# A change to a kernel

A Trainium2 kernel in Tile. Each change is traced through the code before it is run; then its result is given, and at the end why.

## The inputs

From the reference program:

~~~python
kernel_name = 'mk_adj_resnorm_d1_adj_64_67bb22'
def setup_inputs(seed: int = 0):
    np.random.seed(seed)
    _w = jnp.asarray
    def _rec_inputs():
        import jax
        import jax.numpy as jnp
        _gk = jax.random.key(seed)
        x = -0.000929 + 1 * jax.random.normal(jax.random.fold_in(_gk, 1), (8, 2048, 64), jnp.float32)
        _w = (1.0 + jnp.arange(2048, dtype=jnp.float32)) ** -0.5
        _w = _w / _w.mean()
        _pij = jnp.clip(0.00390625 * _w[:, None] * _w[None, :], 0.0, 1.0)
        _a = jax.random.uniform(jax.random.fold_in(_gk, 2), (2048, 2048)) < _pij
        adj = _a.astype(jnp.int32)
        return x, adj
    x, adj = _rec_inputs()
    def _L0_gnn_setup():
        import jax, jax.numpy as jnp
        import numpy as np
        NEG = -1e+16
        LN_EPS = 1e-05
        def _gat_layer(h, mask, b):
            scores = jnp.einsum('...nd,...md->...nm', h, h)
            scores = jnp.where(mask, scores, NEG)
            attn = jax.nn.softmax(scores, axis=-1)
            return jnp.einsum('...nm,...md->...nd', attn, h) + b
        key = jax.random.key(seed)
        ks = jax.random.split(key, 6)
        B, N, C, H, D = (8, 2048, 64, 4, 64)
        x = jax.random.normal(ks[0], (B, N, C), dtype=jnp.float32)
        graph = jax.random.randint(ks[1], (N, N), 0, 2, dtype=jnp.int32)
        bnd_h = float(np.sqrt(6.0 / (C + D)))
        Wh = jax.random.uniform(ks[2], (H, D, C), jnp.float32, -bnd_h, bnd_h)
        bh = jnp.zeros((H, D), jnp.float32)
        bnd_o = float(np.sqrt(6.0 / (H * D + D)))
        Wo = jax.random.uniform(ks[3], (D, H * D), jnp.float32, -bnd_o, bnd_o)
        bo = jnp.zeros((D,), jnp.float32)
        gamma = jnp.ones((D,), jnp.float32)
        beta = jnp.zeros((D,), jnp.float32)
        return {'x': x, 'graph': graph, 'Wh': Wh, 'bh': bh, 'Wo': Wo, 'bo': bo, 'gamma': gamma, 'beta': beta}
    _L0_gnn_all = _L0_gnn_setup()
    _L0_gnn_in = {k: v for k, v in _L0_gnn_all.items() if k in ('Wh', 'bh', 'Wo', 'bo', 'gamma', 'beta', )}
    del _L0_gnn_all
    return {
        "x": x,
        "adj": adj,
        "L0_gnn_Wh": _L0_gnn_in["Wh"],
        "L0_gnn_bh": _L0_gnn_in["bh"],
        "L0_gnn_Wo": _L0_gnn_in["Wo"],
        "L0_gnn_bo": _L0_gnn_in["bo"],
        "L0_gnn_gamma": _L0_gnn_in["gamma"],
        "L0_gnn_beta": _L0_gnn_in["beta"],
    }
~~~

## The kernel

This version passes the check below. Parts that the changes do not touch are left out, as marked.

~~~python
from contextlib import ExitStack
import math
import concourse.bass as bass
import concourse.tile as tile
from concourse import mybir
from concourse.masks import make_identity
from concourse._compat import with_exitstack
F32 = mybir.dt.float32
I32 = mybir.dt.int32
BF16 = mybir.dt.bfloat16
U8 = mybir.dt.uint8
U16 = mybir.dt.uint16
AF = mybir.ActivationFunctionType
OP = mybir.AluOpType
# ... lines 15 to 19 left out
HUB = 56
SET = 12
# ... lines 22 to 26 left out
def general_kernel(ctx: ExitStack, tc: tile.TileContext, x, adj, Wh, bh, Wo, bo, gamma, beta, out):
    nc = tc.nc
    B, N, C = x.shape
    H, D, _ = Wh.shape
    P = 128
    NB = N // P
    GI = 2
    GR = GI * P
    NG = NB // GI
    HP = H // 2
    HALF = N // 2
    const = ctx.enter_context(tc.tile_pool(name="const", bufs=1))
    big = ctx.enter_context(tc.tile_pool(name="big", bufs=1))
    epool = ctx.enter_context(tc.tile_pool(name="epool", bufs=4 * GI))
    work = ctx.enter_context(tc.tile_pool(name="work", bufs=1))
    small = ctx.enter_context(tc.tile_pool(name="small", bufs=8))
    psum = ctx.enter_context(tc.tile_pool(name="psum", bufs=2, space=bass.MemoryType.PSUM))
    def slot(dtype, name):
        return epool.tile([P, N], dtype, tag="e", name=name)
# ... lines 46 to 48 left out
    def evacuate(dst, src):
        turn[0] += 1
        if turn[0] % 2:
            nc.scalar.copy(dst, src)
        else:
            nc.vector.tensor_copy(dst, src)
# ... lines 55 to 65 left out
    def load_x(bp):
        st = slot(F32, f"x{bp}").rearrange("p (c b d) -> p c b d", b=2, d=C)
        for b2 in range(2):
            nc.sync.dma_start(out=st[:, :, b2, :], in_=x[2 * bp + b2].rearrange("(c p) d -> p c d", p=P))
        return st
    def transpose_x(bp, st):
        xT[bp] = big.tile([P, N], F32, tag="xT", name=f"xT{bp}", bufs=2)
        for c in range(N // 512):
            p = bank(f"px{bp}_{c}")
# ... lines 75 to 78 left out
    x0 = load_x(0)
# ... lines 80 to 97 left out
    hNs = [big.tile([P, NB, 3, D], F32, name=f"hN{k}") for k in range(2)]
    h2N = big.tile([P, NB, 3, D], F32, name="h2N")
    h2T = big.tile([P, N], F32, name="h2T")
# ... lines 101 to 103 left out
    def load_mask(r):
        st = slot(I32, f"adj{r}")
        nc.sync.dma_start(out=st, in_=adj[r * P:(r + 1) * P, :])
        diag = st[:, r * P:(r + 1) * P]
        nc.vector.tensor_tensor(diag, diag, ident, OP.add)
        bias[r] = const.tile([P, N], BF16, name=f"bias{r}")
        nc.gpsimd.tensor_scalar(bias[r], st, 0.0, NEG, OP.is_le, OP.mult)
    class Unit:
# ... lines 112 to 115 left out
        def prepare(self):
# ... lines 117 to 121 left out
            n, rows = self.n, slice(self.b2 * C, (self.b2 + 1) * C)
            w = whT[rows, self.hp * P:(self.hp + 1) * P]
            xt = xT[self.bp]
            self.hT = big.tile([P, N], F32, tag="hT", name=f"hT{n}")
            for c in range(N // 512):
                p = bank(f"ph{n}_{c}")
# ... lines 128 to 130 left out
            for c in range(NB // 4):
                p = bank(f"pn{n}_{c}")
# ... lines 133 to 139 left out
        def scores(self, g, step):
# ... lines 141 to 143 left out
            if half == 0:
                if r not in bias:
                    load_mask(r)
                for j in range(2):
                    self.E[g, i, j] = (slot(F32, f"e{n}_{g}_{i}_{j}"),
                                       small.tile([P, 2], F32, tag="mx", name=f"mx{n}_{g}_{i}_{j}"))
            ps = [psum.tile([P, HALF], F32, tag="s", name=f"s{n}_{g}_{step}_{j}") for j in range(2)]
            for c in range(HALF // 512):
                for j in range(2):
                    rows = slice(j * D, (j + 1) * D)
# ... lines 154 to 156 left out
            cols = slice(half * HALF, (half + 1) * HALF)
            for j in range(2):
                e, mx = self.E[g, i, j]
                nc.vector.tensor_tensor_reduce(
                    out=e[:, cols], in0=ps[j], in1=bias[r][:, cols], scale=-1.0,
                    scalar=mx[:, 0:1] if half else FMAX, op0=OP.add, op1=OP.min,
# ... lines 163 to 165 left out
        def values(self, g, between):
            n = self.n
            O = [psum.tile([P, GR], F32, tag=f"o{j}", name=f"o{n}_{g}_{j}", bufs=1) for j in range(2)]
            def turned(m):
                p = bank(f"pt{n}_{g}_{m}")
# ... lines 171 to 174 left out
                t = work.tile([P, 512], F32, tag="et", name=f"et{n}_{g}_{m}", bufs=2)
                if m % 8 in (1, 4, 7):
                    nc.vector.tensor_copy(t, p)
                else:
                    nc.scalar.copy(t, p)
                return t
            t = None
            for m in range(NB):
# ... lines 183 to 186 left out
                ahead = turned(m + 1) if m + 1 < NB else None
                for j in range(2):
                    nc.tensor.matmul(O[j], self.hN[:, m, j:j + 2, :].rearrange("p a d -> p (a d)"),
                                     t[:, j * GR:(j + 1) * GR], start=(m == 0), stop=(m == NB - 1))
# ... lines 191 to 194 left out
            lo, hi = slice(0, D), slice(D, 2 * D)
            rz = work.tile([P, GR], F32, tag="rz", name=f"rz{n}_{g}")
            z = work.tile([P, GR], F32, tag="z", name=f"z{n}_{g}")
# ... lines 198 to 202 left out
            nc.vector.tensor_scalar(z, z, b, None, OP.add)
            nc.vector.scalar_tensor_tensor(z, z, SLOPE, z, OP.mult, OP.max)
            return lambda: self.finish(g, z) if self.second else self.project(g, z)
        def project(self, g, z):
            p = bank(f"pp{self.n}_{g}")
            w = woT[:, self.hp, :]
            rows = slice(self.b2 * D, (self.b2 + 1) * D)
# ... lines 210 to 222 left out
        def finish(self, g, z):
            n, K = self.n, 2 * GI
            p = bank(f"pf{n}_{g}")
# ... lines 226 to 230 left out
            y = work.tile([P, K, D], F32, tag="y", name=f"y{n}_{g}", bufs=2)
            def norm(src, tag):
                st = small.tile([P, 4, K], F32, tag="st", name=f"st{n}_{g}_{tag}", bufs=2)
                sq = work.tile([P, K, D], F32, tag="rz", name=f"sq{n}_{g}_{tag}")
                nc.vector.tensor_reduce(st[:, 0, :], src, AX.X, OP.add)
                nc.vector.tensor_scalar(st[:, 0, :], st[:, 0, :], 1.0 / D, None, OP.mult)
                nc.vector.tensor_tensor(y, src, st[:, 0, :].unsqueeze(2).to_broadcast([P, K, D]), OP.subtract)
                nc.vector.tensor_mul(sq, y, y)
                nc.vector.tensor_reduce(st[:, 1, :], sq, AX.X, OP.add)
                nc.vector.tensor_scalar(st[:, 2, :], st[:, 1, :], 1.0 / D, EPS, OP.mult, OP.add)
# ... lines 241 to 258 left out
    todo = [(u, g) for u in units for g in range(NG)]
    started = False
    rest = None
    xst = None
    for k, (u, g) in enumerate(todo):
        if not started:
            if rest is not None:
                rest()
                rest = None
# ... lines 268 to 271 left out
        v, gv = todo[k + 1] if k + 1 < len(todo) else (None, 0)
# ... lines 273 to 275 left out
        if u.second and u.bp + 1 < B // 2:
            if g == NG - 5:
                xst = load_x(u.bp + 1)
            if g == NG - 3:
                transpose_x(u.bp + 1, xst)
        def between(s):
            nonlocal rest
            if started:
                v.scores(gv, s)
            if s == 1 and rest is not None:
                rest()
                rest = None
        rest = u.values(g, between)
    rest()
@with_exitstack
def fast_kernel(ctx: ExitStack, tc: tile.TileContext, x, adj, Wh, bh, Wo, bo, gamma, beta, out, flag):
    nc = tc.nc
    B, N, C = x.shape
    H, D, _ = Wh.shape
    P = 128
    NB = N // P
    Q = B // 2
    HP = H // 2
    K1 = D + 1
    PW = 2 * K1
    ROW = Q * PW
    PO = 2 * (D + 1)
    NS = (N - HUB) // SET
    NG = NS // 2
    M = SET * H
    GM = 2 * Q * SET
    SEG, KEEP = 8, 32
    FIRST = 60
    NR = (NS + FIRST - 1) // FIRST
    S10 = 10
    HALFN = N // 2
    NHB = (NS + S10 - 1) // S10
    assert NS * SET == N - HUB and NG * 2 == NS and HUB % 4 == 0 and NS % 2 == 0
    const = ctx.enter_context(tc.tile_pool(name="const", bufs=1))
# ... lines 315 to 321 stand in the diff
    def two(name, tag="s", **kw):
        return psum.tile([P, 2, 512], F32, tag=tag, name=name, **kw)
    def half(k):
        return slice(k * 64, (k + 1) * 64)
    def rows_tile(name):
        return rowp.tile([P, Q, PW], F32, tag="rows", name=name)
    def sums(p):
        return slice(p * K1, (p + 1) * K1)
    nc.scalar.preload_act_table_set("natural_log_exp_and_others")
    ident = const.tile([P, P], F32, name="ident")
    make_identity(nc, ident)
    identb = const.tile([P, P], BF16, name="identb")
    nc.vector.tensor_copy(identb, ident)
    share = [const.tile([P, n], F32, name=f"share{k}") for k, n in enumerate([HALFN, HALFN, HALFN, 512, 512, 2 * 456])]
    wnat = share[3][:, :H * C].rearrange("p (h c) -> p h c", h=H)
    whT = early.tile([P, H * D], F32, name="whT")
    gram = early.tile([P, H, P], F32, name="gram")
    wos = share[3][:D, H * C:H * C + H * D]
    woT = early.tile([P, HP, D], F32, name="woT")
    bhp = early.tile([P, HP], F32, name="bhp")
    bob = early.tile([P, 2, D], F32, name="bob")
    gam = const.tile([P, D], F32, name="gam")
    bet = const.tile([P, D], F32, name="bet")
    table1 = dram.tile([N, ROW], F32, name="table1")
    table2 = dram.tile([N, ROW], F32, name="table2")
    NV = (NS + 7) // 8
    rall = const.tile([P, NG + 2, 8], F32, name="rall")
    rall2 = const.tile([P, NV + 1, 8], F32, name="rall2")
    xT = early.tile([P, Q, N], F32, name="xT")
    own = const.tile([P, Q, NS * SET], F32, name="own")
    ownh = const.tile([P, 2, 2 * HUB], F32, name="ownh")
    keysi = const.tile([P, NS], I32, name="keysi")
    index = const.tile([P, NS], I32, name="index")
    mask = const.tile([P, NS, M], U8, name="mask")
    maskh = const.tile([P, NB, HUB * H], U8, name="maskh")
    maskt = const.tile([P, NHB, HUB], U8, name="maskt")
    es = [early.tile([P, 912], F32, name=f"e{k}") for k in range(2)]
    rowts = [early.tile([P, PW], F32, name=f"rowt{k}") for k in range(4)]
    over = const.tile([P, 12], F32, name="over")
    shifts = const.tile([P, 3], F32, name="shifts")
    ones = const.tile([P, 1], F32, name="ones")
    bits = const.tile([P, SET], I32, name="bits")
# ... lines 364 to 372 stand in the diff
    NCH = HALFN
    in_round = [min(FIRST, NS - FIRST * r) for r in range(NR)]
    pieces = [(r, t, m) for r in range(NR) for t in range((in_round[r] + S10 - 1) // S10) for m in range(2)]
    load_x(0)
    hubraw = [early.tile([HUB, NCH], I32, tag="raw", name=f"hubraw{k}", bufs=3) for k in range(2)]
    for k in range(2):
        nc.sync.dma_start(out=hubraw[k], in_=adj[0:HUB, k * NCH:(k + 1) * NCH])
    for r in range(2):
        nc.sync.dma_start(out=wnat[half(r)], in_=Wh.rearrange("h d c -> d h c"))
    nc.sync.dma_start(out=wos, in_=Wo)
    load_x(1)
    with nc.allow_non_contiguous_dma(reason="a few hundred bytes of parameters"):
        nc.gpsimd.dma_start(out=bhp, in_=bh.rearrange("(q e) d -> (e d) q", e=2))
    for k in range(2):
        nc.gpsimd.dma_start(out=bob[:, k, :], in_=bo.partition_broadcast(P))
    nc.gpsimd.dma_start(out=gam, in_=gamma.partition_broadcast(P))
    nc.gpsimd.dma_start(out=bet, in_=beta.partition_broadcast(P))
    nc.gpsimd.memset(shifts[:, 0:1], -SHIFT1)
# ... lines 391 to 404 stand in the diff
            for r in range(2):
                w = wnat[half(r), h, :]
                nc.tensor.matmul(pw[half(r), r, h * D:(h + 1) * D], w, w, start=True, stop=True)
                nc.tensor.matmul(pw[half(r), r, (H + h) * D:(H + h + 1) * D], w, ident[half(r), half(r)],
                                 start=True, stop=True)
        for r in range(2):
            nc.vector.tensor_copy(gram[half(r), :, half(r)], pw[half(r), r, :H * D].rearrange("c (h e) -> c h e", h=H))
            nc.scalar.copy(whT[half(r), :], pw[half(r), r, H * D:])
        po = two("po")
        for hp in range(HP):
            nc.tensor.matmul(po[:, 0, hp * D:(hp + 1) * D], wos[:, hp * P:(hp + 1) * P], ident[:D, :D], start=True, stop=True)
# ... lines 416 to 419 left out
    def leaky(cat, n, name):
        z = work.tile([P, HP, 2, n], F32, tag="z", name=name, bufs=3)
        for hp in range(HP):
            nc.scalar.activation(z[:, hp], cat[:, :, hp * n:(hp + 1) * n], AF.Identity, bias=bhp[:, hp:hp + 1], scale=1.0)
        return z
    def leak(z):
        f = z.rearrange("p q s n -> p (q s n)")
        nc.vector.scalar_tensor_tensor(f, f, SLOPE, f, OP.mult, OP.max)
    def project(ot, cat, n):
        for hp in range(HP):
            for s in range(2):
                for j in range(2):
                    h = 2 * hp + j
                    nc.tensor.matmul(cat[half(j), s, hp * n:(hp + 1) * n], whT[half(s), h * D:(h + 1) * D],
                                     ot[half(s), h, :], start=True, stop=True)
    spare = own.bitcast(BF16).rearrange("p q n -> p (q n)")
    hubm = spare[:HUB, :N]
    hubs = spare[:HUB, N:N + NS * SET]
# ... lines 438 to 443 left out
    def hub_mask():
        pm = two("pm")
        for m in range(NB):
            nc.tensor.matmul(pm[:, m // 8, (m % 8) * HUB:(m % 8 + 1) * HUB], hubm[:, m * P:(m + 1) * P],
                             identb[:HUB, :HUB], start=True, stop=True)
        for k in range(2):
            nc.vector.tensor_scalar(
                maskh[:, k * 8:(k + 1) * 8, :].rearrange("p m (n h) -> p (m n) h", h=H),
                pm[:, k, :8 * HUB].unsqueeze(2).to_broadcast([P, 8 * HUB, H]), 0.0, 255.0, OP.is_equal, OP.mult)
    def hub_sets(b):
        return b * S10, min(S10, NS - b * S10)
    def hub_by_sets(c):
        k = slice(c * SET // 4, (c + 1) * SET // 4)
        nc.scalar.copy(hubs.rearrange("n (s k) -> n s k", k=SET)[:, :, k],
                       hubm[:, HUB:].rearrange("n (k s) -> n s k", s=NS)[:, :, k])
    def hub_mask_sets():
        pm = two("pms")
# ... lines 461 to 465 left out
        for b0, n in ((0, 9), (9, NHB - 10), (NHB - 1, 1)):
            np_ = hub_sets(b0)[1] * SET
            nc.vector.tensor_scalar(maskt[:np_, b0:b0 + n, :].rearrange("p b n -> p (b n)"),
                                    pm[:np_, b0 // 9, b0 % 9 * HUB:(b0 % 9 + n) * HUB], 0.0, 255.0, OP.is_equal, OP.mult)
    yh = share[5][:, :4 * HUB * H].rearrange("p (t n) -> p t n", t=2)
    def hub_columns():
        py = two("pyh")
# ... lines 473 to 478 left out
    def turn_x(i):
        tp = two(f"px{i}")
        turn(tp[:, 0, :], xrow[i])
        nc.scalar.copy(xT[:, :, i * P:(i + 1) * P], tp[:, 0, :].rearrange("c (q n) -> c q n", q=Q))
    def hub_scores(i, t):
        sp = two(f"sh{i}_{t}")
# ... lines 485 to 495 left out
    hubo = [two(f"oh{t}", "o") for t in range(2)]
    def hub_values(i, t):
        for v in range(2):
            for k in range(2):
                for p in range(2):
                    for u in range(2):
                        c0 = (2 * p + k) * HW + (2 * v + u) * HV
                        nc.tensor.matmul(hubo[t][half(u), v, k * PO + p * K1:k * PO + (p + 1) * K1], es[t][:, c0:c0 + 64],
                                         xrow[i][:, 2 * t + k, sums(p)], start=(i == 0 and k == 0 and p == 0),
                                         stop=(i == NB - 1), skip_group_check=True)
    def hub_end(t):
        op = hubo[t][:, :, :2 * PO].rearrange("a v (k c) -> a v k c", k=2)
        r = rall[:, NG + t, :].rearrange("a (v k p) -> a v k p", v=2, k=2)
        osb = keys[0][:, t * 512:(t + 1) * 512].rearrange("p (v k c) -> p v k c", v=2, k=2)
        nc.vector.reciprocal(r, op[:, :, :, 0:PO:PO - 1])
        nc.vector.tensor_tensor(osb.rearrange("a v k (p c) -> a v k p c", p=2),
                                op[:, :, :, 1:1 + 2 * D].rearrange("a v k (p c) -> a v k p c", p=2),
                                r.unsqueeze(4).to_broadcast([P, 2, 2, 2, D]), OP.mult)
        hub_osb[t] = osb
    def hub_later(t, new):
        n = 2 * HUB
        osb = hub_osb[t]
        def turn_back():
# ... lines 519 to 522 left out
            ot = held["oth", t] = work.tile([P, H, n], F32, tag="ot", name=f"otbh{t}")
            nc.scalar.copy(ot.rearrange("c h (w n) -> c h w n", w=8),
                           pt.rearrange("c (w n) -> c w n", w=8)[:, :, :HV].rearrange("c w (n h) -> c h w n", h=H))
        def through_heads():
            cat = new(f"cath{t}", "C")
            project(held.pop(("oth", t)), cat, n)
            z = held["zh", t] = leaky(cat, n, f"zh{t}")
            leak(z)
        def to_table():
            z = held.pop(("zh", t))
# ... lines 533 to 540 left out
            nc.vector.tensor_tensor(r[:n, 1:1 + P], ph[:n, 1, :P], bob[:n].rearrange("n p d -> n (p d)"), OP.add)
            dst = table2[:HUB, :].rearrange("n (q c) -> q n c", q=Q)
            for k in range(2):
                nc.sync.dma_start(out=dst[2 * t + k], in_=r[k * HUB:(k + 1) * HUB])
        return [turn_back, through_heads, to_table]
    hub_osb = {}
    keys = share[:2]
    cand = share[4][:, :SEG * KEEP]
    best = share[4][:, SEG * KEEP:SEG * KEEP + P]
    ahead = {}
    byset = adj[HUB:, :].rearrange("(k s) m -> k s m", s=NS)
    def load_adj(r, t, m):
# ... lines 553 to 555 left out
        raw = early.tile([120, NCH], I32, tag="raw", name=f"raw{r}_{t}_{m}", bufs=3)
        nc.sync.dma_start(out=raw[:np_], in_=byset[:, s0:s0 + ns, m * NCH:(m + 1) * NCH])
        if m == 0:
            ahead[r, t] = early.tile([120, 2, HALFN + 80], BF16, tag="a", name=f"a{r}_{t}", bufs=5)
# ... lines 560 to 563 left out
        if m == 1:
            c0 = (HUB + s0) // 2
            for h in range(2):
                d = a[:np_, h, c0:c0 + NS // 2 * SET].rearrange("p (k c) -> p k c", k=SET)[:, :, :ns // 2]
                nc.gpsimd.affine_select(out=d, in_=d, pattern=[[-ns, SET], [-2, ns // 2]], base=-h,
                                        channel_multiplier=1, compare_op=OP.not_equal, fill=1.0)
    def powers_of(ns, g):
        return powers[:ns * SET, g * 32:(g + 1) * 32] if ns == S10 else powers6[:ns * SET, g, :]
    last = NS % S10
    powers6 = early.tile([120, 3, 32], BF16, name="powers6")
    if last:
        nc.gpsimd.memset(powers6, 0.0)
    def make_powers6():
        g = in_round[NR - 1] // S10 % 3
# ... lines 578 to 589 stand in the diff
        pk = new(f"pk{r}_{t3}")
        for h in range(2):
            c = (2 * t3 + h) * 32
# ... lines 593 to 602 stand in the diff
        todo = []
        if r == 0:
            nc.gpsimd.memset(cand, 0.0)
        def top(src, dst, last):
            def job():
                nc.vector.max(out=dst, in_=src)
                if not last:
                    nc.vector.match_replace(out=src, in_to_replace=dst, in_values=src, imm_value=-1.0)
            return job
        for j in range(ns):
            for i in range(KEEP // 8):
                k = j * KEEP + i * 8
                todo.append(top(kv[:, j, :], cand[:, k:k + 8], i == KEEP // 8 - 1))
# ... lines 616 to 619 left out
        todo.append(merge)
        for i in range(P // 8):
            todo.append(top(cand, best[:, i * 8:(i + 1) * 8], i == P // 8 - 1))
# ... lines 623 to 625 left out
        def slots():
            nc.vector.tensor_copy(over[:, 2 * r + 1:2 * r + 2], best[:, P - 1:P])
            pb = two(f"pb{r}")[:, 0, :] if r == 0 else bank[0]
# ... lines 629 to 631 left out
            t = work.tile([P, 14, SET], I32, tag="member", name=f"spare{r}").rearrange("p s k -> p (s k)")
            nc.vector.tensor_scalar(index[:, s0:s0 + n_r], keysi[:, s0:s0 + n_r], N - 1, None, OP.bitwise_and)
            nc.vector.tensor_scalar(t[:, :n_r], keysi[:, s0:s0 + n_r], float(N), float(N), OP.is_lt, OP.mult)
            nc.vector.tensor_tensor(index[:, s0:s0 + n_r], index[:, s0:s0 + n_r], t[:, :n_r], OP.add)
        slots.turns = True
        todo.append(slots)
        def members(a, b):
            def job():
                w = b - a
                t = work.tile([P, 14, SET], I32, tag="member", name=f"member{a}")
                nc.vector.tensor_tensor(t[:, :w], keysi[:, a:b].unsqueeze(2).to_broadcast([P, w, SET]),
                                        bits.unsqueeze(1).to_broadcast([P, w, SET]), OP.bitwise_and)
                nc.vector.tensor_scalar(mask[:, a:b, :].rearrange("p s (k h) -> p (s k) h", h=H),
                                        t[:, :w].rearrange("p s k -> p (s k)").unsqueeze(2).to_broadcast([P, w * SET, H]),
                                        0.0, 255.0, OP.is_equal, OP.mult)
# ... lines 647 to 652 stand in the diff
    LEAD = 9
    RING = 4 * LEAD
    def gather(table, s, layer, new):
        t = rows[layer, s] = new(f"g{layer}_{s}")
        bound = {} if layer == 2 and s < RING else dict(bounds_check=N - 1, oob_is_err=False)
        nc.gpsimd.indirect_dma_start(out=t.rearrange("n q c -> n (q c)"), out_offset=None, in_=table,
                                     in_offset=bass.IndirectOffsetOnAxis(ap=index[:, s:s + 1], axis=0), **bound)
    def own_rows(m):
        w = min(4, NS - 4 * m)
        t = held["x", m] = work.tile([P, 2 * GM], F32, tag="xo", name=f"xo{m}", bufs=2)
        src = xT[:, :, HUB:].rearrange("c q (k s) -> c s q k", s=NS)[:, 4 * m:4 * m + w]
        nc.gpsimd.tensor_copy(t[:, :w * 48].rearrange("c (s q k) -> c s q k", s=w, q=Q), src)
    def columns(g, cat):
        n = min(4, NS - 4 * (g // 2)) * 48
        for k in range(2):
            nc.tensor.matmul(cat[:, k, 2 * GM:2 * GM + n], gram[:, g % 2 * 2 + k, :], held["x", g // 2][:, :n], start=True, stop=True)
    def keep_columns(g, cat):
        n = min(4, NS - 4 * (g // 2)) * 48
        if g % 2 == 0:
            held["y", g // 2] = work.tile([P, 2 * GM, H], F32, tag="yg", name=f"y{g // 2}", bufs=2)
        nc.scalar.copy(held["y", g // 2][:, :n, g % 2 * 2:g % 2 * 2 + 2], cat[:, :, 2 * GM:2 * GM + n].rearrange("p a n -> p n a"))
    def scores(g, sp):
        xt = held.pop(("T", 1, g)).rearrange("c j (q n) -> c j q n", q=Q)
# ... lines 676 to 692 left out
    def values(g, op):
        e = es[g % 2]
        rw = [rows.pop((1, 2 * g + j)) for j in range(2)]
# ... lines 696 to 701 left out
    def invert(g, op):
        v = op.rearrange("a j (k c) -> a (j k) c", k=2)[:, :, :2 * (D + 2)].rearrange("a w (s c) -> a w s c", s=2)
        osb = held["o", g] = work.tile([P, 4, 2, D], F32, tag="osb", name=f"osb{g}")
# ... lines 705 to 707 left out
        nc.vector.tensor_tensor(osb, v[:, :, :, 1:K1], r.unsqueeze(3).to_broadcast([P, 4, 2, D]), OP.mult)
    def turned(op):
        return op.rearrange("a j (k c) -> a (j k) c", k=2)[:, :, 2 * (D + 2):2 * (D + 2) + 112]
    def turn_values(g, op):
        osb = held.pop(("o", g))
        for w in range(4):
            nc.tensor.transpose(turned(op)[:, w, :], osb[:112, w].rearrange("a s c -> a (s c)"), ident[:112, :112])
    def keep_values(g, op):
        ot = held["ot", g] = work.tile([P, H, GM], F32, tag="ot", name=f"otb{g}")
        v = turned(op)
        for p in range(2):
            nc.scalar.copy(ot.rearrange("c h (p w n) -> c p h w n", p=2, w=4)[:, p],
                           v[:, :, p * 64:p * 64 + M].rearrange("c w (n h) -> c h w n", h=H))
    def second_maps(g, ph):
        z = held.pop(("z", g))
        for hp in range(HP):
            for p in range(2):
                src = z[:, hp, :, p * 48:(p + 1) * 48].rearrange("k s (w n) -> k s w n", w=4)
                dst = ph[half(p), :].rearrange("k (w s n) -> k s w n", w=4, s=2)
                nc.tensor.matmul(dst, woT[:, hp, :], src, start=(hp == 0), stop=(hp == HP - 1))
    def keep_own(g, ph):
        t = held["own", g] = work.tile([P, GM], F32, tag="own", name=f"own{g}")
# ... lines 730 to 732 left out
    def second_rows(g, pr):
        nc.tensor.transpose(pr, held.pop(("own", g)), ident)
    def keep_rows(g, pr):
        r = rowts[g % 4]
        nc.vector.tensor_tensor(r[:GM, 1:1 + P], pr, bob[:GM].rearrange("n p d -> n (p d)"), OP.add)
        dst = table2[HUB:, :].rearrange("(n s) (q c) -> s q n c", s=NS, q=Q)
        for j in range(2):
            (nc.scalar if j and g >= NG - 2 else nc.sync).dma_start(out=dst[2 * g + j], in_=r[j * 48:(j + 1) * 48])
    xbs = [early.tile([P, 8, D], F32, name=f"xb{k}") for k in range(2)]
    table3 = dram.tile([NV + 1, P, 8 * D], F32, name="table3")
    def nodes(t, v):
        s0 = 8 * v
        b0 = 2 * (t % 2) + t // 2
        def part(ap, a):
# ... lines 747 to 749 left out
        return part
# ... lines 751 to 756 left out
        for k in range(4):
            for a in range(2):
                src, w = nodes(k, v)(x, a)
                p0 = k * 32 + a * SET
                nc.sync.dma_start(out=t[p0:p0 + SET].rearrange("p (f w) c -> p f (w c)", f=2)[:, :, :w * D], in_=src)
    def add_beta(v):
        t = xbs[v % 2]
        nc.gpsimd.tensor_tensor(t, t, bet.unsqueeze(1).to_broadcast([P, 8, D]), OP.add)
        nc.sync.dma_start(out=table3[v], in_=t.rearrange("p b d -> p (b d)"))
    todo = {}
    def more(n):
# ... lines 768 to 775 stand in the diff
    hub_mask()
    hub_columns()
    load_x(2)
    load_x(3)
    picks = []
    def some(n):
        for _ in range(n):
            if picks:
                picks.pop(0)()
    def turns():
        return bool(picks) and getattr(picks[0], "turns", False)
# ... lines 787 to 797 stand in the diff
            nc.gpsimd.memset(over, 0.0)
            for k in range(SET):
                nc.gpsimd.memset(bits[:, k:k + 1], N << k)
            nc.gpsimd.memset(shifts[:, 2:3], EPS)
            nc.gpsimd.memset(ones, 1.0)
            for t in rowts + xbs:
                nc.gpsimd.memset(t, 1.0)
            if last:
                make_powers6()
        for t in range(2):
            hub_scores(i, t)
            if t == 0 and i + 1 < NB:
                turn_x(i + 1)
# ... lines 811 to 836 stand in the diff
        nc.vector.memset(e[:, 768:784], 1.0)
    begin.close()
    psumk = ctx.enter_context(tc.tile_pool(name="psumk", bufs=1, space=bass.MemoryType.PSUM))
    bank = [psumk.tile([P, 512], F32, name=f"bank{k}") for k in range(2)]
    begin = ExitStack()
    psum1 = begin.enter_context(tc.tile_pool(name="psum1", reuse_waits="tile", bufs=1, space=bass.MemoryType.PSUM))
    def one(name, tag):
        return psum1.tile([P, 2, 512], F32, tag=tag, name=name)
    def late_two(name):
        return one(name, "S")
    NU = (NS + 3) // 4
    sets = [list(range(4 * u, min(4 * u + 4, NS))) for u in range(NU)]
    bd = [t.rearrange("p (k q n) -> p k q n", k=4, q=Q) for t in (share[2][:, :512], share[2][:, 512:], share[4])]
    es2 = [t.rearrange("p (b k n) -> p b k n", b=2 * Q, k=4) for t in share[:2]]
    esh = [share[5][:, k * 456:(k + 1) * 456] for k in range(2)]
    ownb = share[3][:, :Q * 2 * HUB].rearrange("c (q p n) -> c q p n", q=Q, p=2)
    linked = maskh[:, 1:10, :].rearrange("p m n -> p (m n)")[:, :NS * SET].rearrange("p (s k) -> p s k", k=SET)
    def spread_own(u):
        w = len(sets[u])
        for p in range(2):
            src = own[half(p), :, sets[u][0] * SET:(sets[u][0] + w) * SET]
            nc.scalar.copy(bd[u % 3][half(p), :w, :, 16 * p:16 * p + SET], src.rearrange("c q (k n) -> c k q n", k=w))
# ... lines 859 to 866 left out
    def link():
        nc.vector.tensor_scalar(index[:, :RING], index[:, :RING], N - 1, None, OP.bitwise_and)
# ... lines 869 to 879 left out
    def hub_scores2(k, sp):
# ... lines 881 to 883 left out
        for q in range(Q):
            if b == NHB:
                keys = ownh[:, q // 2, q % 2 * HUB:(q % 2 + 1) * HUB]
            else:
                keys = own[:, q, b * S10 * SET:b * S10 * SET + n]
            nc.tensor.matmul(sp[:n, q * 2 * HUB:(q + 1) * 2 * HUB], keys, ownb[:, q, :, :].rearrange("c p n -> c (p n)"),
                             start=True, stop=True)
    def hub_lift2(k):
        b = hub_order[k]
        n = HUB if b == NHB else hub_sets(b)[1] * SET
        sp = held.pop(("sh", k))
# ... lines 895 to 900 left out
    def hub_values2(k):
# ... lines 902 to 905 left out
        rw = rows.pop(("h", k))
        for q in range(Q):
            for p in range(2):
                c0 = (2 * q + p) * HUB
                nc.tensor.matmul(oh2[half(p), q * W2 + p:q * W2 + p + K1], e[:n, c0:c0 + 64], rw[:n, q, sums(p)],
                                 start=(first and q == 0), stop=last, skip_group_check=True)
    def hub_step(k, sp):
        if k <= NHB:
            hub_scores2(k, sp)
            hub_lift2(k)
        if 0 < k <= NHB + 1:
# ... lines 917 to 927 stand in the diff
            weigh(i + 1, sp)
        if i >= 1 and slow and len(slow) % 3:
            slow.pop(0)()
        cat = one(f"cat{i}", "C") if i <= NG else None
        if i < NG:
            ph, pr = cat[:, 0, 384:384 + GM], cat[:GM, 1, 384:512]
        else:
            cat = one(f"cat{i}", "S" if i == NG + 1 else "C")
            ph, pr = cat[:, 0, :GM], cat[:GM, 1, :P]
        if 0 <= i - 1 < NG:
            project(held.pop(("ot", i - 1)), cat, GM)
            held["z", i - 1] = leaky(cat, GM, f"z{i - 1}")
        if 0 <= i + 2 < NG:
            t = held["T", 1, i + 2] = work.tile([P, 2, 512], F32, tag="xTg", name=f"xTg{i + 2}", bufs=3)
            for k in range(2):
                nc.scalar.copy(t[:, k, :], bank[k])
        if 0 <= i + 1 < NG:
            lift(i + 1)
        if 0 <= i < NG:
# ... lines 947 to 949 left out
        if 0 <= i + LOOK < NG and i > -3:
            for j in range(2):
                gather(table1, 2 * (i + LOOK) + j, 1, rows_tile)
        if NG - LOOK <= i < NG - 1:
            for j in range(2):
                k = 2 * (i - NG + LOOK) + j
                hub_block(k, rows_tile(f"gh{k}"))
        if i + 6 < NG and i % 2 == 0 and i >= -2:
            own_rows((i + 6) // 2)
        if i >= 60 and i % 2 == 0 and ahead_of_second:
            ahead_of_second.pop(0)()
        if 0 <= (i - 30) // 2 <= NV:
            (add_beta if i % 2 else load_own)((i - 30) // 2)
        if 0 <= i - 1 < NG:
            leak(held["z", i - 1])
        if i >= 0:
            if turns():
                some(1)
            if slow and len(slow) % 3 == 0:
                slow.pop(0)()
            more(1)
            if todo3 and i == todo3[0][0]:
                make_keys(2, todo3.pop(0)[1], late_two)
            if not picks:
                ready = done
            if not picks and not todo3 and done < NS:
                picks = pick(2)
                done = NS
            assert i + 1 + LOOK >= NG or 2 * (i + 1 + LOOK) + 1 < ready
        if 0 <= i - 2 < NG:
# ... lines 980 to 986 stand in the diff
        if 0 <= i - 3 < NG:
            keep_rows(i - 3, pr)
# ... lines 989 to 995 stand in the diff
        if 0 <= i < NG:
            turn_values(i, op)
            keep_values(i, op)
        if 0 <= i + 3 < NG:
            turn(bank[1], rows[1, 2 * (i + 3) + 1])
        if NG - 3 <= i < NG:
            hub_step(i - NG + 3, bank[0])
    for k in range(3, 9):
        hub_step(k, one(f"sh{k}", "OSC"[k % 3])[:, 0, :])
    assert not picks and not pieces and not todo3 and done == NS and not ahead_of_second
    begin.close()
    stage.close()
    late = ctx.enter_context(tc.tile_pool(name="late", reuse_waits="tile", bufs=2))
    psum2 = ctx.enter_context(tc.tile_pool(name="psum2", reuse_waits="tile", bufs=1, space=bass.MemoryType.PSUM))
    def bank2(name, tag, bufs=1):
        return psum2.tile([P, 2, 512], F32, tag=tag, name=name, bufs=bufs)
    xts = [late.tile([P, 2, 512], F32, name=f"xts{k}", bufs=1) for k in range(4)]
    hrows = [late.tile([P, Q, PW], F32, name=f"hrows{k}", bufs=1) for k in range(6)]
    rowt2 = [late.tile([P, Q, PW], F32, name=f"rows2_{k}", bufs=1) for k in range(RING)]
# ... lines 1015 to 1028 left out
    def scores2(u):
        w = len(sets[u])
        sp = bank[0].rearrange("p (k n) -> p k n", k=4)
        for k, s in enumerate(sets[u]):
            xt = held["T", 2, s // 2].rearrange("c j (q n) -> c j q n", q=Q)
            for q in range(Q):
                nc.tensor.matmul(sp[q * 32:(q + 1) * 32, k, :], bd[u % 3][:, k, q, :], xt[:, s % 2, q, :], start=True, stop=True,
                                 tile_position=(0, q * 32))
        e = held["E", u] = late.tile([P, 4, P], F32, tag="eT", name=f"eT{u}", bufs=2)
        nc.scalar.activation(e[:, :w], sp[:, :w], AF.Exp, bias=shifts[:, 1:2], scale=1.0)
    def turn_scores(u):
        w = len(sets[u])
        e = held.pop(("E", u))
# ... lines 1042 to 1045 left out
    def keep_scores(u, a):
        w = len(sets[u])
        te = held.pop(("te", u))
        on = linked[:, sets[u][0]:sets[u][0] + w, :]
        nc.vector.tensor_tensor(es2[a][:, :, :w, a * SET:(a + 1) * SET], te.rearrange("p k (b n) -> p b k n", n=16)[:, :, :w, :SET],
                                on.unsqueeze(1).to_broadcast([P, 2 * Q, w, SET]), OP.mult)
    def values2(op, sets, e, a, more):
        for k, s in enumerate(sets):
            rw = rows.pop((2, s))
            for f in range(2):
                for t in range(4):
                    q, p = 2 * f + t % 2, t // 2
                    nc.tensor.matmul(op[t * 32:(t + 1) * 32, f, k * W2 + p:k * W2 + p + K1], e[:, 2 * q + p, k, :],
                                     rw[:, q, sums(p)], start=(a == 0 and k == 0), stop=(k >= more), skip_group_check=True,
                                     tile_position=(0, t * 32))
    batches = {}
    def norm(name, v, i, vals, dens, nb, store):
# ... lines 1063 to 1067 left out
        row = lambda t: t.unsqueeze(1).to_broadcast([P, nb, D])
# ... lines 1069 to 1071 left out
        def first():
# ... lines 1073 to 1076 left out
            nc.vector.tensor_tensor(y if len(vals.shape) < 4 else y.rearrange("p (f w) d -> p f w d", f=2), vals,
                                    col(r) if len(vals.shape) < 4 else
                                    r.rearrange("p (f w) -> p f w", f=2).unsqueeze(3).to_broadcast([P, 2, nb // 2, D]), OP.mult)
        def act():
            nc.vector.scalar_tensor_tensor(flat(y), flat(y), SLOPE, flat(y), OP.mult, OP.max)
        def mean(k):
            def job():
                nc.vector.tensor_reduce(st[:, k, :], y, AX.X, OP.add)
            return job
        def centre(k):
            def job():
                nc.vector.scalar_tensor_tensor(y, col(st[:, k, :]), -1.0 / D, y, OP.mult, OP.add)
                sqs[k] = late.tile([P, 8, D], F32, tag="sq", name=f"sq{k}_{name}", bufs=4)[:, :nb]
                nc.scalar.square(flat(sqs[k]), flat(y))
            return job
        def var(k):
            def job():
                if at[k] not in batches:
                    batches[at[k]] = late.tile([P, 2, 8], F32, tag="var", name=f"var{at[k]}", bufs=6), []
                t, used = batches[at[k]]
                used.append((k, nb))
                nc.vector.tensor_reduce(t[:, k, :nb], sqs.pop(k), AX.X, OP.add)
            return job
        def scale(k):
            nc.vector.tensor_tensor(y, y, col(batches[at[k]][0][:, k, :nb]), OP.mult)
        def again():
            scale(0)
            nc.vector.tensor_tensor(y, y, row(gam), OP.mult)
            nc.vector.tensor_tensor(y, y, xr[:, :nb], OP.add)
# ... lines 1106 to 1118 left out
    def norm_sets(v, op):
        def store(y):
            for t in range(4):
                for a in range(2):
                    dst, w = nodes(t, v)(out, a)
                    p0 = t * 32 + a * SET
                    queue = nc.sync if v < NV - 1 else (nc.sync, nc.scalar, nc.gpsimd)[(2 * t + a) % 3]
                    queue.dma_start(out=dst, in_=y[p0:p0 + SET].rearrange("p (f w) c -> p f (w c)", f=2)[:, :, :w * D])
# ... lines 1127 to 1135 left out
    def spread(u, parts):
        for k, part in enumerate(parts):
            for t in range(2):
                at = jobs.setdefault((u + k, t), [])
                if k == 0:
                    at[:0] = part[t]
                else:
                    at.extend(part[t])
    def work_on(u, t):
        for job in jobs.pop((u, t), ()):
            job()
    def turn2(u, part):
        for s in part:
# ... lines 1149 to 1152 left out
            nc.scalar.copy(xts[s // 2 % 4][:, s % 2, :], tp)
    tot = late.tile([P, 8], F32, name="tot", bufs=1)
    def range_of(k, r):
        f = r.rearrange("p g k -> p (g k)")
        nc.vector.tensor_reduce(tot[:, 2 * k:2 * k + 1], f, AX.X, OP.add)
# ... lines 1158 to 1160 left out
    def lists_fit():
        nc.vector.tensor_reduce(tot[:, 4:5], over, AX.X, OP.max)
        nc.vector.tensor_scalar(tot[:, 4:5], tot[:, 4:5], float(N), None, OP.is_lt)
    def in_limits():
# ... lines 1165 to 1167 left out
        fl = late.tile([1, 1], I32, name="fl", bufs=1)
# ... lines 1169 to 1171 left out
    for u in range(-3, NU + 5):
# ... lines 1173 to 1189 left out
        for _ in range(2 if u == -3 else 1):
# ... lines 1191 to 1213 left out
    assert not jobs
def gat_kernel(tc: tile.TileContext, x, adj, Wh, bh, Wo, bo, gamma, beta, out):
    nc = tc.nc
    with tc.tile_pool(name="flags", bufs=1, space=bass.MemoryType.DRAM) as pool:
        flag = pool.tile([1, 1], I32, name="flag")
# ... lines 1219 to 1245 left out
~~~

## The check

Each version is built for the chip and then run in the instruction-level simulator with its race detector on. The run must end, and the outputs must be finite and agree with the reference within bounds. A version can fail by a data race, a semaphore race, a deadlock, NaN or inf, wrong values, a read of memory that it has not written, or a refusal by the build. The simulator fills memory that was never written with NaN and refuses most reads of bytes that still belong to an earlier tile. Tile gives a tile its slot at its first write; tiles of one tag take their slots in the order in which the code first writes them, while other ready work may be reordered; a deadlock over slots is found when the kernel is built.

## Change 1, to the kernel above

~~~diff
--- before.py
+++ after.py
@@ -315,7 +315,8 @@
     dram = ctx.enter_context(tc.tile_pool(name="scratch", bufs=1, space=bass.MemoryType.DRAM))
     stage = ExitStack()
     early = stage.enter_context(tc.tile_pool(name="early", bufs=1))
-    rowp = stage.enter_context(tc.tile_pool(name="rowp", bufs=10))
+    ROWS = 10
+    rowp = stage.enter_context(tc.tile_pool(name="rowp", bufs=ROWS))
     work = stage.enter_context(tc.tile_pool(name="work", bufs=2))
     begin = ExitStack()
     psum = begin.enter_context(tc.tile_pool(name="psum", bufs=2, space=bass.MemoryType.PSUM))
@@ -364,9 +365,10 @@
     xrow = {}
     def load_x(i):
         t = xrow[i] = rows_tile(f"x{i}")
-        nc.vector.memset(t[:, :, 0:PW:PW - 1], 1.0)
+        if i < ROWS:
+            nc.vector.memset(t[:, :, 0:PW:PW - 1], 1.0)
         for p in range(2):
-            nc.scalar.dma_start(out=t[:, :, 1 + p * D:1 + (p + 1) * D],
+            nc.sync.dma_start(out=t[:, :, 1 + p * D:1 + (p + 1) * D],
                                 in_=x[p::2, i * P:(i + 1) * P, :].rearrange("q n c -> n q c"))
     def save_x(i):
         nc.sync.dma_start(out=table1[i * P:(i + 1) * P, :], in_=xrow[i].rearrange("n q c -> n (q c)"))
@@ -391,14 +393,24 @@
     nc.gpsimd.memset(shifts[:, 1:2], -SHIFT2)
     nc.gpsimd.memset(gram, 0.0)
     powers = early.tile([120, P], BF16, name="powers")
-    number = share[2].bitcast(U16).rearrange("p (h c) -> p h c", h=2)
+    number = share[2].bitcast(BF16).rearrange("p (h c) -> p h c", h=2)
+    adds = early.tile([64, 32], BF16, name="adds")
     def make_powers():
         nc.gpsimd.memset(powers, 0.0)
         d = powers[:, :126].rearrange("p (g c) -> p g c", g=3)[:, :, :10]
         for k in range(SET):
             nc.gpsimd.affine_select(out=d, in_=d, pattern=[[0, 3], [-1, 10]], base=-10 * k, channel_multiplier=1,
-                                    compare_op=OP.not_equal, fill=float(1 << k))
-        nc.gpsimd.iota(number, [[1, 2], [2, SEG // 2], [SEG, HALFN // (SEG // 2)]], base=0, channel_multiplier=0)
+                                    compare_op=OP.not_equal, fill=float(N << k))
+        n = HALFN // (SEG // 2)
+        count = work.tile([P, 2, 512], F32, tag="xTg", name="count", bufs=3).rearrange("p a b -> p (a b)").bitcast(I32)
+        nc.gpsimd.memset(adds, 0.0)
+        nc.gpsimd.memset(number[:64], 0.0)
+        for row, steps in ((0, (0, SEG, 0)), (32, (1, 0, 2))):
+            nc.gpsimd.memset(adds[row:row + 1], 1.0)
+            for h in range(2):
+                part = count[row:row + 1]
+                nc.gpsimd.iota(part, [[steps[1], n], [steps[2], SEG // 2]], base=h * steps[0], channel_multiplier=0)
+                nc.gpsimd.tensor_copy(number[row:row + 1, h, :], part)
     def weights():
         pw = two("pw")
         for h in range(H):
@@ -578,12 +590,10 @@
         d = powers6[:last * SET, g, 10 * g:10 * g + last]
         for k in range(SET):
             nc.gpsimd.affine_select(out=d, in_=d, pattern=[[-1, last]], base=-last * k, channel_multiplier=1,
-                                    compare_op=OP.not_equal, fill=float(1 << k))
-    def keep_keys(dst, pk, part, h):
+                                    compare_op=OP.not_equal, fill=float(N << k))
+    def keep_keys(dst, pk):
         w = HALFN // (SEG // 2)
-        nc.vector.scalar_tensor_tensor(dst.rearrange("p (j q) -> p j q", q=w),
-                                       pk.rearrange("p b c -> p (b c)").rearrange("p (q j) -> p j q", q=w),
-                                       float(N), number[part, h, :].rearrange("p (j q) -> p j q", q=w), OP.mult, OP.add)
+        nc.scalar.copy(dst.rearrange("p (j q) -> p j q", q=w), pk.rearrange("p b c -> p (b c)").rearrange("p (q j) -> p j q", q=w))
     def make_keys(r, t3, new):
         n = in_round[r]
         groups = [(t, min(S10, n - S10 * t)) for t in range(3 * t3, min(3 * t3 + 3, (n + S10 - 1) // S10))]
@@ -593,10 +603,11 @@
             for b in range(2):
                 for i, (t, ns) in enumerate(groups):
                     nc.tensor.matmul(pk[c:c + 32, b, :], powers_of(ns, t % 3), ahead[r, t][:ns * SET, h, b * 512:(b + 1) * 512],
-                                     start=(i == 0), stop=(i == len(groups) - 1), tile_position=(0, c))
-        for h in range(2):
-            part = slice((2 * t3 + h) * 32, (2 * t3 + h + 1) * 32)
-            keep_keys(keys[r % 2][part, :], pk[part], part, h)
+                                     start=(i == 0), stop=False, tile_position=(0, c))
+                nc.tensor.matmul(pk[c:c + 32, b, :], adds[:33], number[:33, h, b * 512:(b + 1) * 512],
+                                 start=False, stop=True, tile_position=(0, c))
+        part = slice(2 * t3 * 32, (2 * t3 + 2) * 32)
+        keep_keys(keys[r % 2][part, :], pk[part])
     def pick(r):
         kv = keys[r % 2].rearrange("p (j q) -> p j q", j=SEG // 2)
         ns = SEG // 2
@@ -647,6 +658,7 @@
             return job
         for a in range(s0, s0 + n_r, 14):
             todo.append(members(a, min(a + 14, s0 + n_r)))
+            todo[-1].later = a >= 14
         return todo
     rows = {}
     held = {}
@@ -768,8 +780,8 @@
         for _ in range(n):
             if pieces:
                 load_adj(*pieces.pop(0))
+    make_powers()
     more(2)
-    make_powers()
     hub_links()
     weights()
     turn_x(0)
@@ -787,11 +799,15 @@
     for e in es:
         nc.vector.memset(e[:, 4 * HW:], 1.0)
     pend = None
+    saved = 0
     for i in range(NB):
         if i + 4 < NB:
             load_x(i + 4)
-        save_x(i)
-        more(2 if i < 7 else 1)
+        more(2 if i < 10 else 1)
+        for _ in range(0 if i < 3 else 1 if i < 8 else 2):
+            if saved <= i:
+                save_x(saved)
+                saved += 1
         if i == 6:
             nc.gpsimd.memset(rall[:, NG:, :], 1.0)
             nc.gpsimd.memset(rall2, 1.0)
@@ -811,26 +827,33 @@
             if pend:
                 hub_values(*pend)
             pend = i, t
-            if t == 1 and i in (3, 6):
-                make_keys(0, (i - 3) // 3, two)
-                if i == 6:
+            if t == 1 and i in (3, 7):
+                make_keys(0, (i - 3) // 4, two)
+                if i == 7:
                     picks = pick(0)
-            if t == 1 and i in (9, 15):
-                make_keys(1, (i - 9) // 6, two)
-            if t == 0 and 10 <= i < 14:
-                hub_by_sets(i - 10)
-            if t == 0 and i == 14:
+            if t == 1 and i in (11, 14):
+                make_keys(1, (i - 11) // 3, two)
+            if t == 0 and 9 <= i < 13:
+                hub_by_sets(i - 9)
+            if t == 0 and i == 13:
                 hub_mask_sets()
             some(3)
+    own_rows(0)
+    own_rows(1)
+    for g in range(2):
+        cat = two(f"cat_{g}")
+        columns(g, cat)
+        keep_columns(g, cat)
     hub_values(*pend)
-    while picks:
-        picks.pop(0)()
+    assert saved == NB
+    rest = [job for job in picks if getattr(job, "later", False)]
+    for job in picks:
+        if job not in rest:
+            job()
     LOOK = 5
     for g in range(LOOK - 2):
         for j in range(2):
             gather(table1, 2 * g + j, 1, rows_tile)
-    own_rows(0)
-    own_rows(1)
     for t in range(2):
         hub_end(t)
     for e in es:
@@ -917,11 +940,11 @@
             hub_values2(k - 1)
     ahead_of_second = ([clear_own] + [lambda t=t: nc.vector.memset(t, 0.0) for t in bd + es2] + [clear_ends, link] +
                        [lambda u=u: spread_own(u) for u in range(3)])
-    picks = pick(1)
+    picks = rest + pick(1)
     ready, done = FIRST, 2 * FIRST
     todo3 = [(10, 0), (14, 1)]
     slow = hub_later(0, one) + hub_later(1, one)
-    for i in range(-4, NG + 3):
+    for i in range(-3, NG + 3):
         if 0 <= i + 1 < NG:
             sp = one(f"s{i + 1}", "S")
             scores(i + 1, sp)
@@ -980,7 +1003,7 @@
             second_maps(i - 2, ph)
         if 0 <= i - 3 < NG:
             second_rows(i - 3, pr)
-        if 0 <= i + 4 < NG + NG % 2:
+        if 2 <= i + 4 < NG + NG % 2:
             columns(i + 4, cat)
         if 0 <= i - 2 < NG:
             keep_own(i - 2, ph)
@@ -989,7 +1012,7 @@
         for _ in range((2 if i < 22 or i % 2 else 1) if i >= 0 else 0):
             if not turns():
                 some(1)
-        if 0 <= i + 4 < NG + NG % 2:
+        if 2 <= i + 4 < NG + NG % 2:
             keep_columns(i + 4, cat)
         if 0 <= i + 3 < NG:
             turn(bank[0], rows[1, 2 * (i + 3)])
~~~

### Trace

1. The hunks, in order.
- `ROWS = 10` names the count of `rowp`. No space changes.
- `load_x`: the memset of columns 0 and 129 of a `[128, 4, 130]` "rows" tile runs only for `i < ROWS`. The x loads move from the scalar queue to the sync queue.
- `number` becomes a BF16 view of `share[2]`; new `adds` is `[64, 32]` BF16 (64 bytes a partition); new `count` is a work tile with tag "xTg". The powers become `N << k`.
- `keep_keys` becomes one `nc.scalar.copy`; `make_keys` adds one matmul per bank half.
- `later` marks some member jobs; `make_powers()` moves before `more(2)`.
- `save_x` lags under a counter `saved`; `more(2)` runs up to i = 9; `make_keys`, `hub_by_sets` and `hub_mask_sets` move to other trips.
- Columns of groups 0 and 1 move before the main loop, which now starts at -3; any remaining `later` member jobs join `pick(1)`.

2. Constants: N = 2048, HUB = 56, SET = 12 give NS = 166, NG = 83, NB = 16. Also Q = 4, K1 = 65, PW = 130, so `0:PW:PW - 1` names columns 0 and 129.

3. `load_x` by hand. `load_x(0..3)` run before the loop, and trip i calls `load_x(i + 4)` while i < 12. Tiles x0 to x9 take the ten slots, with their memsets. Trip 6 calls `load_x(10)`: `rows_tile("x10")` is a new tile of tag "rows", so it takes a slot that an earlier x tile has released. The guard `if i < ROWS` is false. The only writes are the two DMAs into `t[:, :, 1 + p * D:1 + (p + 1) * D]`: columns 1 to 64 for p = 0, columns 65 to 128 for p = 1. Nothing writes columns 0 and 129 of x10.

4. Does anything read those columns under the name x10? `hub_values(10, t)` reads `xrow[i][:, 2 * t + k, sums(p)]`: `sums(0)` is columns 0 to 64 and `sums(1)` columns 65 to 129. `save_x(10)` reads `xrow[i].rearrange("n q c -> n (q c)")`, all 520 columns. Both read columns 0 and 129.
The physical bytes still hold 1.0 from an earlier x tile, since its DMAs never touched those columns. The numbers would therefore be right, but the bytes belong to the earlier tile. A stale read of that kind is what the check refuses. x10 to x15 all have it.

5. Could another write claim those bytes first? Between `load_x(10)` and its readers, the printed code touches xrow[10] in `turn_x`, which reads, and in the two consumers. The gathers that use the tag come after the loop. In layer 1 a gather with `oob_is_err=False` may skip rows, but its destination names the whole tile; the x DMAs name only columns 1 to 128. That case does not cover this one. The suspicion stands.

6. Slot pressure from the late saves. Saves 0 to 4 run on trips 3 to 7, 5 and 6 on trip 8, 7 and 8 on trip 9, 9 and 10 on trip 10, and one each on trips 11 to 15. `saved` ends at 16, which meets `assert saved == NB`. x10 (trip 6) needs one released tile and x0 was saved on trip 3; x15 (trip 11) needs x5, saved on trip 8. No cycle. The DMA queue change is legal, as sync issues plain copies.

7. Tag "a", five slots. Pieces come in order (r, t, m), two per tile. After trip 7 the count is 2 + 16 = 18, so the ninth tile is first written before `make_keys(0, 1)` in code order, while the first call on trip 3 freed three. That ninth write must wait for `make_keys(0, 1)`. Does it cycle? That call reads only the fourth to sixth tiles, all loaded by trip 4, and does not depend on the ninth; it can be scheduled ahead. The twelfth tile on trip 10 and `make_keys(1, 0)` on trip 11 behave alike. No cycle appears in the printed lines; the cast lines of `load_adj` are left out.

8. The number matmul. `number[:64]` and `adds` are cleared, then rows 0 and 32 are filled, so all 33 contracted rows are written. Row 0 holds 8q (at most 2040, a multiple of 8, exact in BF16) and row 32 holds h + 2j (at most 7). Column order c = 4q + j matches `"p (q j) -> p j q"`. The powers reach 2048 · 2^11, and the sum stays below 2^23, exact in fp32. Each `count` row has 256 · 4 = 1024 entries and is written before its copy.
The group opens with `start=(i == 0)` and the adds matmul uses `start=False`. The Trainium skill's PSUM page says a first_mm matmul clears bits over the bank and the quadrants written, and each c is its own quadrant, so groups at other c are unharmed. It also warns about different row tiles writing one bank; here both operands start at row 0, so the row groups overlap rather than lie apart. This closes.

9. Does `share[2]` keep the numbers until the last use? `make_keys(2, ...)` runs around trips 10 and 14; the `bd` memsets come from `ahead_of_second` at i >= 60. It closes. ScalarE reading PSUM and writing 64 SBUF partitions from 0 or 64 is legal.

10. Key timing: `make_keys(0,0)` needs 6 pieces and has 10; `(0,1)` needs 12 and has 18; `(1,0)` needs 18 and has 24; `(1,1)` needs 24 and has more. `hub_mask_sets` on trip 13 follows `hub_by_sets` on trips 9 to 12.

11. Loop start. Trip -3 turns group 0 into the banks, and trip -2 copies them. Gathers 0 to 2 are made beforehand and trip -2 makes group 3. Columns for group 2 run on trip -2 from `held["x", 1]`, made by `own_rows(1)`; `xT` is complete since `turn_x(15)` ran on trip 14. The members marked `later` start at set 14, group 7; `some(3)`, run twice a trip, finishes them before the main loop, so `rest` is empty. This closes. The `ready` assertion has 39 jobs to finish before trip 24 at two a trip, with some lines left out; it appears to hold.

12. Weighing. The slot pressure, arithmetic, PSUM flags and start-up order close on the printed lines. The certain fault is in steps 3 to 5: on every schedule x10 to x15 read columns 0 and 129 that their own tile never wrote. Expected: a refused read of another tile's bytes, first at x10 in `save_x` or `hub_values`. The remaining doubt is whether the check sees ownership at that granularity, since the stale value is the right one.

Verdict before the run: it reads memory that it has not written, or goes out of bounds (chance of passing: 12 in 100).

### Result

The version read memory that it had not written, or went out of bounds.

~~~text
RuntimeError: Attempt to read data for sbuf tensor x10_756 (id: 80) accessed memory that's potentially conflicting with
  - x0_120 (line 328, id: 41)
~~~

## Trying a fix

Steps 3 to 5 found this fault. The reader's tile is `x10_756`, id 80; the earlier owner is `x0_120`, id 41, placed at line 328, so x10 took the slot of x0. The repair must write columns 0 and 129 under every x tile's own name.

~~~diff
--- before.py
+++ after.py
@@ -366,6 +366,5 @@
     def load_x(i):
         t = xrow[i] = rows_tile(f"x{i}")
-        if i < ROWS:
-            nc.vector.memset(t[:, :, 0:PW:PW - 1], 1.0)
+        nc.vector.memset(t[:, :, 0:PW:PW - 1], 1.0)
         for p in range(2):
             nc.sync.dma_start(out=t[:, :, 1 + p * D:1 + (p + 1) * D],
~~~

With the memset on all sixteen tiles, columns 0 and 129 join the DMA columns 1 to 128, so each reader finds 520 owned columns. The memset of x10 on trip 6 waits for the save of x0 on trip 3; that of x15 on trip 11 waits for the save of x5 on trip 8. Both saves stand earlier, so no cycle arises. The main risk is a second fault in the number matmuls or the left-out lines, neither yet judged on values. Chance of passing: 84 in 100.

The patched version passed the check.

The pass confirms that writing columns 0 and 129 of every x tile ends the refusal, and that no second fault was hidden behind it; the patched version was not run on a chip. The patch cures the fault with the writes that the reads need and adds no other order. It gives up one part of the change, the six skipped memsets of x10 to x15, and leaves `ROWS` only as the name of the slot count.

## Why change 1 failed

The deciding rule comes from the check's text: most reads of bytes that still belong to an earlier tile are refused, and here the read was refused whatever they hold. Before the change an unconditional memset in `load_x` protected these lines.

Only the checker objects. By the code, each slot's first x tile put 1.0 in those columns, x DMAs never touch them, and the row gathers into this tag come after the loop, so a chip would read the right values (not run).

The trace in hindsight. Steps 3 to 5 decided it, and they hold: the false guard, the columns that the DMAs cover and the readers of the other two.

Step 12's "first at x10 in `save_x` or `hub_values`" left out `turn_x(10)`, which runs on trip 9, earlier in the code; whether it reads the two columns depends on the left-out body of `turn`.

Step 7 rested partly on left-out cast lines, and step 11's job count on left-out lines of `pick`. The patched version leaves those parts as they were, so its pass settles both doubts for the simulator, along with the slot pressure of step 6. The failing run settles step 12's doubt: the check tracks ownership finely enough to see two columns that the new tile did not write.

To carry over. When a change skips re-initialising part of a pool tile because its slot already holds the value, check that every byte read under the new tile's name is written under that name; the simulator refuses most reads of inherited bytes even when the value is right.
